# A change to a kernel

A Trainium2 kernel in raw Bass. Each change is traced through the code before it is run; then its result is given, and at the end why.

## The inputs

The reference program's inputs, by name, type and shape:

~~~text
x: float32 [6250, 64]
src: int32 [206250]
dst: int32 [206250]
edge_attr_4: float32 [206250, 4]
L0_gnn_WM: float32 [4, 128, 64]
L0_gnn_bM: float32 [4, 64]
L0_gnn_WU: float32 [4, 1216, 64]
L0_gnn_bU: float32 [4, 64]
L0_gnn_gamma_t: float32 [4, 64]
L0_gnn_beta_t: float32 [4, 64]
L0_gnn_Wmix: float32 [4, 64, 64]
L0_gnn_bmix: float32 [4, 64]
L0_gnn_gamma_o: float32 [4, 64]
L0_gnn_beta_o: float32 [4, 64]
~~~

## The kernel

This version passes the check below. Parts that the changes do not touch are left out, as marked.

~~~python
import math
from contextlib import ExitStack
import concourse.bass as bass
from concourse import mybir
F32, I32, BF16 = mybir.dt.float32, mybir.dt.int32, mybir.dt.bfloat16
ALU = mybir.AluOpType
ACT = mybir.ActivationFunctionType
AX = mybir.AxisListType
ds = bass.ds
P = 128
N = 6250
E = 206250
D = 64
LAYERS = 4
AGGS = 6
DELTA = 2.5
EPS = 1e-5
TILES = -(-N // P)
TT = TILES + 1
HALF = TT // 2
DUMMY = TILES
LAST = N - (TILES - 1) * P
FC = HALF * P
VALID = ((HALF - 1) * P + LAST, (HALF - 1) * P)
BLOCK = 550
BLOCKS = E // BLOCK
SEARCHES = TILES + 1
ROUND = 64
WIN_STEP, WIN = 16, ROUND + 16
WINDOWS = E // WIN_STEP + 1
WIN_DIRECT = (E - WIN) // WIN_STEP + 1
TAIL0 = WIN_DIRECT * WIN_STEP
TAIL_REAL = E - TAIL0
TAIL = (WINDOWS - WIN_DIRECT - 1) * WIN_STEP + WIN
GROUP, SLOTS = 7, 3
BODY = GROUP * SLOTS
ITERS = -(-(ROUND + -(-E // P)) // BODY)
COLS = ITERS * BODY
FLATC = COLS + ROUND
COUNTING = max(ROUND + 2, ITERS)
BIG_TILES = -(-(E // (ROUND + 1)) // P)
BIG_GROUP = 4
BINS = ROUND + 2
BT = BINS * TILES
SCAN_CHUNKS = 7
SCAN = BT // SCAN_CHUNKS
PAY = D + 4
HUGE = 3.0e38
WIDE = 4 * P
FULL = VALID[1] // WIDE
A_AB, A_U, A_U0, A_MIX, A_BM, A_COL = 0, 128, 704, 768, 832, 896
A_ALL = A_COL + 6
NU = 3 * AGGS // 2
W_AB, W_U0, W_MIX, W_BM, W_COL, W_U = 0, 256, 384, 512, 576, 582
W_ALL = W_U + (2 * NU + 1) * D
C_BMIX, C_GT, C_BT, C_GO, C_BO, C_BU = (W_COL + i for i in range(6))
PAIRS = [(5, 0), (1, 2), (4, 3)]
def build(nc, x, src, dst, WM, bM, WU, bU, gamma_t, beta_t, Wmix, bmix, gamma_o, beta_o, out):
    assert E == BLOCKS * BLOCK and BLOCKS <= 512
    assert BT == SCAN * SCAN_CHUNKS and SCAN <= 512 and VALID[1] == FULL * WIDE
    windows = nc.dram_tensor("windows", (WINDOWS, WIN), I32).ap()
    pos_d = nc.dram_tensor("pos_d", (TILES * P, PAY), F32).ap()
    table = nc.dram_tensor("table", (TILES * P, 2 * D), F32).ap()
    with ExitStack() as ctx:
        def sb(name, shape, dt=F32):
            return ctx.enter_context(nc.sbuf_tensor(name, shape, dt))
        def sem(name):
            return ctx.enter_context(nc.semaphore(name))
# ... lines 69 to 73 left out
        tiny = sb("tiny", [P, 1])
        epsc = sb("epsc", [P, 1])
        weights = sb("weights", [P, LAYERS + 1, A_ALL])
        W = sb("W", [P, W_ALL])
        flat = sb("flat", [P, 3, FLATC], I32)
        colo = sb("colo", [1, TT], I32)
        nid = sb("nid", [P, TILES], I32)
        rank_i = sb("rank_i", [P, TILES], I32)
        scal = sb("scal", [P, 8, TT])
        DEG, RDEN, HAS, AMP, ATT, TMP0, TMP1, LEN = (scal[:, k, :] for k in range(8))
        XP = sb("XP", [P, TILES, PAY])
        acc = sb("acc", [P, 2, TT, 2 * D])
        SS, MM = acc[:, 0, :, :], acc[:, 1, :, :]
        MS = sb("MS", [P, TT, 2 * D])
        B = sb("B", [P, TT, D])
        hT = sb("hT", [P, FC])
        HU = sb("HU", [P, TT, D])
        HUT = sb("HUT", [P, FC])
# ... lines 92 to 94 left out
        SM = sb("SM", [P, 2 * D])
        QM = sb("QM", [P, 2 * D])
        XB = sb("XB", [P, 3 * D])
        MMH = sb("MMH", [P, 2 * D])
        VS = sb("VS", [P, 2 * D])
        negid = sb("negid", [P, P])
        ident = D3[:, 0:P]
        WS = sb("WS", [P, P])
        sums_u = sb("sums_u", [P, HALF])
        sums_o = sb("sums_o", [P, FULL + 1])
        col = sb("col", [P, 16])
        Z = MS[:, :, :].rearrange("p t f -> p (t f)")[:, 0:FC]
        OT = MS[:, :, :].rearrange("p t f -> p (t f)")[:, FC:2 * FC]
        AGT = MS[:, 0:9, :].rearrange("p (c s) n -> p c (s n)", c=3)
        JUNK = HU[:, :, :].rearrange("p t f -> p (t f)")
        bank = [ctx.enter_context(nc.psum_tensor(f"bank{i}", [P, 512], F32)) for i in range(8)]
# ... lines 111 to 116 left out
        LT = sb("LT", [64, 1])
        LT2 = sb("LT2", [P, 1])
        used = [0]
        def small(n, dt=F32, rows=P):
            used[0] += n
            assert used[0] <= FC
            v = HUT[0:rows, used[0] - n:used[0]]
            return v if dt == F32 else v.bitcast(dt)
        nd = small(SEARCHES)
        ndi = small(SEARCHES, I32)
        c1 = small(SEARCHES)
        c2 = small(SEARCHES)
        blki = small(SEARCHES, I32)
        rp = small(SEARCHES)
        key = small(TILES)
        binsi = small(COUNTING, I32)
        start_i = small(TILES, I32)
        win_i = small(TILES, I32)
        offb = small(4 * TILES, I32).rearrange("p (k t) -> p k t", k=4)
        body_k = small(COUNTING)
        tail_i = small(TAIL, I32, rows=1)
        flatHU = HU[:, :, :].rearrange("p t f -> p (t f)")
# ... lines 139 to 147 left out
        flatMS = MS[:, :, :].rearrange("p t f -> p (t f)")
# ... lines 149 to 152 left out
        shrug = B[:, :, :].rearrange("p t f -> p (t f)")[:, 0:10 * BLOCK // 2].bitcast(BF16).rearrange("p (s b) -> p s b", b=BLOCK)
        onehot = flatMS[:, 4096:4096 + BT // 2].bitcast(BF16)
        before = flatMS[:, 0:BT]
        pack = acc[:, :, :, :].rearrange("p a t f -> p (a t f)")[:, 0:TT * 3 * ROUND].bitcast(I32).rearrange("p (t w) -> p t w", w=3 * ROUND)
        past = HU[:, 0:TILES, :].bitcast(I32)
        pay = XP
        names = ("passed big_reset big_mx big_mx2 big_ready big_found big_rows kb_done big_v big_next big_added ld_x ld_w ld_smp smp_done smp_ps c1_done win_st tail_ld "
                 "pool_c dve_c c2_done hot_done ps1 ps1_used ps2 rank_done pos_ld win_ld lenT lt_done colps colo_done "
                 "packed flat_done turns_done its_c sc_pos xp_act h0_done h0_ps h0_ev v a "
                 "w_now w_rest a_ps b_ps b_done tab_ready tab_sc idx_ready added cls "
                 "tile_in v_ps var_done vs_done turned agt hu_ps hut_done mean_done sq_done var_sum fold_ps "
                 "aff1 ws_done zb_done leaky mix_ps z_done ot_done aff2 r_done h_next root fin_ps fin_ev fin_sc").split()
        S = {n: sem(n) for n in names}
        gat = [sem(f"gathered{i}") for i in range(SLOTS)]
        blk_s = [sem(f"block_found{i}") for i in range(7)]
        def wait(eng, s, value):
            eng.wait_ge(S[s] if isinstance(s, str) else s, value)
            if not isinstance(value, int):
                eng.sem_inc(S["passed"])
        def chained(eng, name):
            n = [0]
            def step(ins):
                n[0] += 1
                ins.then_inc(S[name], 1)
                eng.wait_ge(S[name], n[0])
            return step
# ... lines 179 to 181 left out
        BIG_STEPS = 17
        STEPS_ALL = 8
        h3 = hT[:, :].rearrange("p (j n) -> p j n", n=P)
# ... lines 185 to 189 left out
        steps = [slice(m * WIDE, min((m + 1) * WIDE, FC)) for m in range(FULL + 1)]
        def load_offsets(dve, c0):
            _, values = nc.values_load_multi_w_load_instructions(
                flat[0:1, 2, ds(c0, GROUP)], engines=[mybir.EngineType.DVE], min_val=0, max_val=DUMMY * 2 * D,
                skip_runtime_bounds_check_because="flat holds tile numbers up to DUMMY, times 2 * D")
            return values
        @block.sync
        def _(sp):
            with nc.allow_non_contiguous_dma(reason="one sample of each block"):
                sp.dma_start(samples_i[0:1, :], bass.AP(dst.tensor, 0, [[E, 1], [BLOCK, BLOCKS]])).then_inc(S["ld_smp"], 16)
            sp.wait_ge(S["dve_c"], 1)
            full = N // TILES
            sp.dma_start(pay[0:full, :, 0:D], x[0:full * TILES, :].rearrange("(p i) f -> p i f", i=TILES)).then_inc(S["ld_x"], 16)
            rest = N - full * TILES
            sp.dma_start(pay[full:full + 1, 0:rest, 0:D], x[full * TILES:N, :].rearrange("(p i) f -> p i f", p=1)).then_inc(S["ld_x"], 16)
            even = WIN_DIRECT // 16 * 16
            sp.dma_start(windows[0:even, :], bass.AP(src.tensor, 0, [[WIN_STEP, even], [1, WIN]])).then_inc(S["win_st"], 16)
            sp.dma_start(windows[even:WIN_DIRECT, :],
                         bass.AP(src.tensor, even * WIN_STEP, [[WIN_STEP, WIN_DIRECT - even], [1, WIN]])).then_inc(S["win_st"], 16)
            sp.dma_start(tail_i[0:1, 0:TAIL_REAL], src[TAIL0:E].rearrange("(p f) -> p f", p=1)).then_inc(S["tail_ld"], 16)
            sp.wait_ge(S["tail_ld"], 16)
            for i in range(WINDOWS - WIN_DIRECT):
                sp.dma_start(windows[WIN_DIRECT + i:WIN_DIRECT + i + 1, :],
                             tail_i[0:1, i * WIN_STEP:i * WIN_STEP + WIN]).then_inc(S["win_st"], 16)
            sp.wait_ge(S["sc_pos"], 16 * TILES)
            sp.dma_start(XP[:, :, :], pos_d.rearrange("(t p) f -> p t f", p=P)).then_inc(S["pos_ld"], 16)
            sp.wait_ge(S["fin_sc"], 16 * TILES)
        @block.scalar
        def _(act):
            act.wait_ge(S["dve_c"], 1)
            for h in range(2):
                r = slice(64 * h, 64 * h + 64)
                w = weights[r, 0:LAYERS, :]
                act.dma_start(w[:, :, A_AB:A_AB + 64], WM[:, 0:64, :].rearrange("l k n -> k l n")).then_inc(S["ld_w"], 16)
                act.dma_start(w[:, :, A_AB + 64:A_AB + 128], WM[:, 64:128, :].rearrange("l k n -> k l n")).then_inc(S["ld_w"], 16)
                act.dma_start(w[:, :, A_U0:A_U0 + 64], WU[:, 0:64, :].rearrange("l k n -> k l n")).then_inc(S["ld_w"], 16)
                act.dma_start(w[:, :, A_MIX:A_MIX + 64], Wmix.rearrange("l k n -> k l n")).then_inc(S["ld_w"], 16)
                for c, pair in enumerate(PAIRS):
                    for s in range(3):
                        k0 = 64 + s * AGGS * D + pair[h] * D
                        o = A_U + c * 192 + s * 64
                        act.dma_start(w[:, :, o:o + 64], WU[:, k0:k0 + D, :].rearrange("l k n -> k l n")).then_inc(S["ld_w"], 16)
                with nc.allow_non_contiguous_dma(reason="one value per partition"):
                    for o, v in ((C_BMIX, bmix), (C_GT, gamma_t), (C_BT, beta_t), (C_GO, gamma_o), (C_BO, beta_o), (C_BU, bU)):
                        act.dma_start(w[:, :, A_COL - W_COL + o:A_COL - W_COL + o + 1], v.rearrange("l (k n) -> k l n", n=1)).then_inc(S["ld_w"], 16)
            act.dma_start(weights[:, 0:LAYERS, A_BM:A_BM + D], bass.AP(bM.tensor, 0, [[0, P], [D, LAYERS], [1, D]])).then_inc(S["ld_w"], 16)
            act.wait_ge(S["win_ld"], 1)
            nc.scalar.activation(TMP1, DEG, ACT.Ln, bias=onesf[:, 0:1]).then_inc(S["a"], 1)
            act.wait_ge(S["h0_done"], 1)
            nc.scalar.activation(c1[:, 0:TILES], c2[:, 0:TILES], ACT.Sqrt, bias=epsc[:, :], scale=1.0 / D).then_inc(S["a"], 1)
            for j in range(HALF):
                act.wait_ge(S["h0_ps"], j + 1)
                ins = nc.scalar.copy(hT[:, j * P:(j + 1) * P], bank[2 + j % 2][:, 0:P]).then_inc(S["h0_ev"], 1)
                if j % 4 == 3 or j == HALF - 1:
                    act.wait_ge(S["h0_ev"], j + 1)
                    act.sem_inc(S["h_next"])
            act.wait_ge(S["turns_done"], 1)
            with act.Fori(0, TT) as t:
                o = act.value_load(colo[0:1, ds(t, 1)], min_val=0, max_val=COLS)
                wait(act, "packed", t + 1)
                wait(act, "flat_done", t + 1)
                nc.scalar.copy(flat[:, :, ds(o, ROUND)],
                               pack[:, ds(t, 1), :].rearrange("p t (k j) -> p (t k) j", k=3)).then_inc(S["flat_done"], 1)
            its = act.value_load(turns[0:1, 0:1], min_val=1, max_val=ITERS)
            with act.Fori(0, LAYERS) as l:
                for m in range(FULL + 1):
                    t0, n = 8 * m, min(8, TT - 8 * m)
                    wait(act, "a_ps", l * (FULL + 1) + m + 1)
                    a3 = bank[5 + m % 2][:, 0:n * D].rearrange("p (t f) -> p t f", f=D)
                    nc.scalar.copy(MS[:, t0:t0 + n, 0:D], a3)
                    nc.scalar.activation(MS[:, t0:t0 + n, D:2 * D], a3, ACT.Square).then_inc(S["tab_ready"], 1)
                def tile(t):
                    k = l * TILES + t
                    at = ds(t, 1)
                    flat2 = lambda v: v[:, at, :].rearrange("p t f -> p (t f)")
                    end = act.value_load(colo[0:1, ds(t + 1, 1)], min_val=0, max_val=COLS)
                    wait(act, "added", l * its * BODY + end + 1)
                    s, q, b = sums[:, ds(t * (2 * D), D)], sums[:, ds(t * (2 * D) + D, D)], flat2(B)
                    nc.scalar.mul(QM[:, 0:D], q, RDEN[:, at])
                    nc.scalar.activation(QM[:, D:2 * D], s, ACT.Square, scale=RDEN[:, at])
                    nc.scalar.mul(XB[:, 0:D], b, DEG[:, at])
                    nc.scalar.mul(XB[:, D:2 * D], b, HAS[:, at])
                    nc.scalar.mul(XB[:, 2 * D:3 * D], b, HAS[:, at])
                    nc.scalar.mul(MMH[:, :], flat2(MM), HAS[:, at])
                    nc.scalar.mul(D3[:, P:2 * P], ident, AMP[:, at])
                    nc.scalar.mul(D3[:, 2 * P:3 * P], ident, ATT[:, at])
                    nc.scalar.copy(SM[:, 0:D], s)
                    nc.scalar.mul(SM[:, D:2 * D], s, RDEN[:, at]).then_inc(S["tile_in"], 1)
                    wait(act, "v_ps", k + 1)
                    nc.scalar.activation(VS[:, 0:D], bank[0][:, 0:D], ACT.Relu).then_inc(S["var_done"], 1)
                    wait(act, "var_done", k + 1)
                    nc.scalar.activation(VS[:, D:2 * D], VS[:, 0:D], ACT.Sqrt, bias=tiny[:, :]).then_inc(S["vs_done"], 1)
                    for c in range(3):
                        wait(act, "turned", 3 * k + c + 1)
                        nc.scalar.copy(AGT[:, c, :], bank[1 + c][:, 0:3 * P]).then_inc(S["agt"], 1)
# ... lines 285 to 295 left out
                def norm(n, src, scale2):
                    wait(act, "mean_done", l * 2 + n + 1)
                    nc.scalar.activation(JUNK[:, 0:VALID[1]], src[:, 0:VALID[1]], ACT.Square, bias=c_nmu,
                                         accum_out=c_sq[:, 0:1])
                    nc.scalar.activation(JUNK[0:64, rest], src[0:64, rest], ACT.Square, bias=c_nmu[0:64, :],
                                         accum_out=c_sq[0:64, 1:2]).then_inc(S["sq_done"], 1)
                    wait(act, "var_sum", l * 2 + n + 1)
                    nc.scalar.activation(c_std, c_var, ACT.Sqrt, bias=epsc[:, :], scale=scale2 / N).then_inc(S["root"], 1)
# ... lines 304 to 313 left out
        def _(pool):
# ... lines 315 to 338 left out
            for t in range(TILES):
                nc.gpsimd.indirect_dma_start(pack[:, t, 0:WIN], None, windows,
                                             bass.IndirectOffsetOnAxis(ap=win_i[:, t:t + 1], axis=0)).then_inc(blk_s[t // 7], 16)
            pool.wait_ge(S["turns_done"], 1)
            more = pool.value_load(extra[0:1, 0:1], min_val=0, max_val=E // ROUND)
            its = pool.value_load(turns[0:1, 0:1], min_val=1, max_val=ITERS)
            with pool.Fori(0, LAYERS) as l:
                for t in range(TILES):
                    if t % 8 == 0:
                        wait(pool, "tab_ready", l * (FULL + 1) + t // 8 + 1)
                    nc.gpsimd.indirect_dma_start(table, bass.IndirectOffsetOnAxis(ap=nid[:, t:t + 1], axis=0),
                                                 MS[:, t, :], None).then_inc(S["tab_sc"], 16)
                wait(pool, "tab_sc", l * (16 * TILES) + 16 * TILES)
# ... lines 352 to 364 left out
                            nc.gpsimd.inc_swdge_sem([S["big_found"], S["big_rows"]], [16, 16 * ROUND], mode="sub")
                            pool.sem_inc(S["big_reset"])
                    pool.sem_inc(S["passed"])
# ... lines 368 to 379 left out
        def _(dve):
            step = chained(dve, "v")
            def take_next_table_weights(l):
                now = weights[:, l:l + 1, :] if isinstance(l, int) else weights[:, ds(l, 1), :]
                now = now.rearrange("p l w -> p (l w)")
                for h in range(2):
                    r = slice(64 * h, 64 * h + 64)
                    nc.vector.tensor_copy(W[r, W_AB + 64 * h:W_AB + 64 * h + 64], now[r, A_AB:A_AB + D])
                    nc.vector.tensor_copy(W[r, W_AB + P + 64 * h:W_AB + P + 64 * h + 64], now[r, A_AB + D:A_AB + 2 * D])
                nc.vector.tensor_copy(W[:, W_BM:W_BM + D], now[:, A_BM:A_BM + D]).then_inc(S["w_now"], 1)
            nc.vector.memset(onesf[:, :], 1.0)
            nc.vector.memset(ones_bf[:, :], 1.0)
            nc.vector.memset(tiny[:, :], 1e-30)
            nc.vector.memset(epsc[:, :], EPS)
            nc.vector.memset(tail_i[0:1, :], 0)
            nc.vector.memset(W[:, :], 0.0)
            nc.vector.memset(sums_u[:, :], 0.0)
            nc.vector.memset(sums_o[:, :], 0.0)
            nc.vector.memset(col[:, :], 0.0)
            nc.vector.memset(scal[:, :, :], 0.0)
            nc.vector.memset(flat[:, 0:2, :], 0)
            nc.vector.memset(flat[:, 2, :], DUMMY * 2 * D)
            nc.vector.memset(pack[:, DUMMY, 0:2 * ROUND], 0)
            nc.vector.memset(weights[:, LAYERS, :], 0.0)
            nc.vector.memset(pay[96:128, :, :], 0.0).then_inc(S["dve_c"], 1)
            dve.wait_ge(S["dve_c"], 1)
            nc.vector.nop().then_inc(S["flat_done"], 1)
            nc.vector.nop().then_inc(S["big_added"], 1)
            nc.vector.nop().then_inc(S["added"], 1)
            nc.vector.nop().then_inc(S["hut_done"], 1)
            dve.wait_ge(S["ld_smp"], 16)
            nc.vector.tensor_copy(samples[0:1, :], samples_i[0:1, :]).then_inc(S["smp_done"], 1)
            dve.wait_ge(S["pool_c"], 6)
            nc.vector.tensor_copy(binsf[:, :], binsi[:, :])
            nc.vector.tensor_scalar(below_bf[:, :], junk[:, 0:P], -1.0, None, ALU.mult)
            step(nc.vector.tensor_copy(nd[:, :], ndi[:, :]))
            nc.vector.tensor_scalar(negid[:, :], ident, -1.0, None, ALU.mult)
# ... lines 417 to 420 left out
            dve.wait_ge(S["smp_ps"], 1)
            for i in range(SEARCHES):
                ins = nc.vector.tensor_scalar(shrug[:, i % 10, 0:BLOCKS], bank[7][:, 0:BLOCKS], nd[:, i:i + 1], 0.0,
                                              ALU.is_lt, ALU.add, accum_out=c1[:, i:i + 1])
                if i % 10 == 9:
                    step(ins)
                    r = slice(i - 9, i + 1)
                    step(nc.vector.tensor_scalar(c1[:, r], c1[:, r], -1.0, 0.0, ALU.add, ALU.max))
                    nc.vector.tensor_copy(blki[:, r], c1[:, r]).then_inc(S["c1_done"], 1)
# ... lines 430 to 461 left out
            nc.vector.tensor_copy(rank_i[:, :], c2[:, 0:TILES]).then_inc(S["rank_done"], 1)
            dve.wait_ge(S["pos_ld"], 16)
            XC = XP[:, :, :].rearrange("p t f -> p f t")
            nc.vector.tensor_copy(DEG[:, 0:TILES], XC[:, D + 2, :])
# ... lines 466 to 471 left out
            x3 = XP[:, :, 0:D]
            h0 = B[:, 0:TILES, :]
            b3 = [P, TILES, D]
            mean, dev = c1[:, 0:TILES], c2[:, 0:TILES]
            sq3 = flatMS[:, 0:TILES * D].rearrange("p (t f) -> p t f", f=D)
            nc.vector.memset(B[:, TILES, :], 0.0)
            step(nc.vector.tensor_reduce(mean, x3, AX.X, ALU.add))
            step(nc.vector.tensor_scalar(mean, mean, 1.0 / D, None, ALU.mult))
            step(nc.vector.tensor_tensor(h0, x3, mean.unsqueeze(2).to_broadcast(b3), ALU.subtract))
            step(nc.vector.tensor_tensor(sq3, h0, h0, ALU.mult))
            nc.vector.tensor_reduce(dev, sq3, AX.X, ALU.add).then_inc(S["h0_done"], 1)
            dve.wait_ge(S["ld_w"], 16 * (2 * (4 + NU + 6) + 1))
            take_next_table_weights(0)
            dve.wait_ge(S["lenT"], 1)
            nc.vector.tensor_reduce(LT[0:TILES, :], bank[0][0:TILES, 0:P], AX.X, ALU.max).then_inc(S["lt_done"], 1)
            nc.vector.tensor_reduce(LT2[:, :], DEG, AX.X, ALU.max).then_inc(S["big_mx"], 1)
            dve.wait_ge(S["a"], 2)
            step(nc.vector.reciprocal(rp[:, 0:TILES], mean))
            step(nc.vector.tensor_tensor(h0, h0, rp[:, 0:TILES].unsqueeze(2).to_broadcast(b3), ALU.mult))
            nc.vector.tensor_scalar(B[:, :, :], B[:, :, :], 0.0, None, ALU.max).then_inc(S["h0_done"], 1)
            dve.wait_ge(S["big_mx2"], 1)
            step(nc.vector.tensor_reduce(LT2[0:1, :], bank[0][0:1, P:2 * P], AX.X, ALU.max))
            step(nc.vector.tensor_scalar(extra[0:1, :], LT2[0:1, :], -1.0, 0.0, ALU.add, ALU.max))
# ... lines 495 to 501 left out
            nc.vector.tensor_copy(turns[0:1, :], turns_f[0:1, :]).then_inc(S["turns_done"], 1)
# ... lines 503 to 527 left out
            nc.vector.tensor_copy(idx[:, :], flat[:, 0, 0:BODY]).then_inc(S["idx_ready"], SLOTS)
# ... lines 529 to 535 left out
                        def step(ins):
                            count[0] += 1
                            ins.then_inc(S["big_v"], 1)
                            wait(dve, "big_v", n * BIG_STEPS + count[0])
# ... lines 540 to 565 left out
                            nc.vector.tensor_copy(big_idx, nxt[:, ds(q * BIG_GROUP, BIG_GROUP)]).then_inc(S["big_next"], 1)
# ... lines 567 to 576 left out
                    nc.vector.tensor_scalar(kb[:, :], kb[:, :], float(ROUND), None, ALU.add).then_inc(S["kb_done"], 1)
# ... lines 578 to 581 left out
                def step(ins):
                    n_step[0] += 1
                    ins.then_inc(S["cls"], 1)
                    wait(dve, "cls", l * STEPS_ALL + n_step[0])
# ... lines 586 to 597 left out
                nc.vector.tensor_copy(W[:, W_COL:W_U], now[:, A_COL:A_ALL]).then_inc(S["w_rest"], 1)
# ... lines 599 to 620 left out
                def norm(n, parts, scale2, gam, bet):
                    wait(dve, "fold_ps", l * 5 + 2 * n + 1 + (n > 0))
                    step(nc.vector.tensor_reduce(c_sum, bank[7][:, 0:parts], AX.X, ALU.add))
                    nc.vector.tensor_scalar(c_nmu, c_sum, -1.0 / N, None, ALU.mult).then_inc(S["mean_done"], 1)
                    wait(dve, "fold_ps", l * 5 + 2 * n + 2 + (n > 0))
                    nc.vector.tensor_reduce(c_var, bank[7][:, 0:2], AX.X, ALU.add).then_inc(S["var_sum"], 1)
                    wait(dve, "root", l * 2 + n + 1)
                    step(nc.vector.reciprocal(c_rstd, c_std))
                    step(nc.vector.tensor_scalar(c_scale, c_rstd, W[:, gam:gam + 1], math.sqrt(scale2), ALU.mult, ALU.mult))
                    return nc.vector.scalar_tensor_tensor(c_bias, c_nmu, c_scale, W[:, bet:bet + 1], ALU.mult, ALU.add)
# ... lines 631 to 653 left out
                    nc.vector.tensor_tensor(hT[:, r], OT[:, r], hT[:, r], ALU.add).then_inc(S["h_next"], 1)
# ... lines 655 to 661 left out
        def _(pe):
            pe.wait_ge(S["smp_done"], 1)
            pe.wait_ge(S["dve_c"], 1)
            nc.tensor.matmul(bank[7][:, 0:BLOCKS], onesf[0:1, 0:P], samples[0:1, :], start=True, stop=True).then_inc(S["smp_ps"], 1)
            pe.wait_ge(S["hot_done"], 1)
            for k in range(SCAN_CHUNKS):
                nc.tensor.matmul(bank[k][:, 0:SCAN], ones_bf[:, :], onehot[:, k * SCAN:(k + 1) * SCAN],
                                 start=True, stop=True).then_inc(S["ps1"], 1)
            for k in range(SCAN_CHUNKS):
                pe.wait_ge(S["ps1_used"], k + 1)
                nc.tensor.matmul(bank[k][:, 0:SCAN], below_bf[:, :], onehot[:, k * SCAN:(k + 1) * SCAN],
                                 start=True, stop=True).then_inc(S["ps2"], 1)
            pe.wait_ge(S["win_ld"], 1)
            nc.tensor.transpose(bank[0][0:TILES, 0:P], LEN[:, 0:TILES], ident).then_inc(S["lenT"], 1)
            pe.wait_ge(S["lt_done"], 1)
            nc.tensor.matmul(bank[1][0:1, 0:TT], LT[0:TILES, :], prefix[0:TILES, :], start=True, stop=True).then_inc(S["colps"], 1)
            pe.wait_ge(S["big_mx"], 1)
            nc.tensor.transpose(bank[0][0:1, P:2 * P], LT2[:, :], ident).then_inc(S["big_mx2"], 1)
            pe.wait_ge(S["h0_done"], 2)
            for j in range(HALF):
                if j >= 2:
                    pe.wait_ge(S["h0_ev"], j - 1)
                nc.tensor.transpose(bank[2 + j % 2][:, 0:P], B[:, 2 * j:2 * j + 2, :], ident).then_inc(S["h0_ps"], 1)
            with pe.Fori(0, LAYERS) as l:
                def project(out_bank, w, ready, done):
                    for m, r in enumerate(steps):
                        if ready == "tab_ready":
                            wait(pe, "h_next", l * len(steps) + m + 1)
                        if m >= 2:
                            wait(pe, ready, l * (FULL + 1) + m - 1)
                        for j in range(r.start // P, r.stop // P):
                            o = (j % 4) * P
                            ins = nc.tensor.matmul(bank[out_bank + m % 2][:, o:o + P], h3[:, j, :], W[:, w:w + P], start=True, stop=True)
                        ins.then_inc(S[done], 1)
                wait(pe, "w_now", l + 1)
                project(5, W_AB, "tab_ready", "a_ps")
                project(1, W_AB + P, "b_done", "b_ps")
                wait(pe, "b_done", (l + 1) * (FULL + 1))
                wait(pe, "w_rest", l + 1)
                def tile(t, half, last):
                    k = l * TILES + t
                    wait(pe, "tile_in", k + 1)
                    nc.tensor.matmul(bank[0][:, 0:D], ident, QM[:, 0:D], start=True, stop=False)
                    nc.tensor.matmul(bank[0][:, 0:D], negid[:, :], QM[:, D:2 * D], start=False, stop=True).then_inc(S["v_ps"], 1)
                    nc.tensor.matmul(bank[1][:, 0:3 * P], SM[:, :], D3[:, :], start=True, stop=False)
                    nc.tensor.matmul(bank[1][:, 0:3 * P], XB[:, 0:2 * D], D3[:, :], start=False, stop=True).then_inc(S["turned"], 1)
                    nc.tensor.matmul(bank[2][:, 0:3 * P], MMH[:, :], D3[:, :], start=True, stop=False)
                    nc.tensor.matmul(bank[2][:, 0:3 * P], XB[:, D:3 * D], D3[:, :], start=False, stop=True).then_inc(S["turned"], 1)
                    wait(pe, "vs_done", k + 1)
                    nc.tensor.matmul(bank[3][:, 0:3 * P], VS[:, :], D3[:, :], start=True, stop=True).then_inc(S["turned"], 1)
                    for c in range(3):
                        wait(pe, "agt", 3 * k + c + 1)
                        for i in range(3):
                            w = W_U + (2 * (3 * c + i) + (1 - half)) * D
                            ins = nc.tensor.matmul(bank[4][:, 0:P], W[:, w:w + P], AGT[:, c, i * P:(i + 1) * P],
                                                   start=False, stop=last and c == 2 and i == 2)
                    if last:
                        ins.then_inc(S["hu_ps"], 1)
                def own(j):
                    nc.tensor.matmul(bank[4][:, 0:P], W[:, W_U0:W_U0 + P], hT[:, ds(j * P, P)], start=True, stop=False)
# ... lines 722 to 749 left out
_INS = ["x", "src", "dst", "WM", "bM", "WU", "bU", "gamma_t", "beta_t", "Wmix", "bmix", "gamma_o", "beta_o"]
def kernel(**inputs):
# ... lines 752 to 756 left out
    for name in _INS:
        a = np.ascontiguousarray(inputs[name if name in ("x", "src", "dst") else "L0_gnn_" + name])
        arrays[f"in_{name}"] = a
        args.append(nc.dram_tensor(f"in_{name}", a.shape, mybir.dt.from_np(a.dtype), kind="ExternalInput").ap())
    out = nc.dram_tensor("out_x", (N, D), F32, kind="ExternalOutput").ap()
# ... lines 762 to 765 left out
~~~

## The check

Each version is built for the chip and then run in the instruction-level simulator with its race detector on. The run must end, and the outputs must be finite and agree with the reference within bounds. A version can fail by a data race, a semaphore race, a deadlock, NaN or inf, wrong values, a read of memory that it has not written, or a refusal by the build. The simulator fills memory that was never written with NaN and refuses most reads of bytes that still belong to an earlier tile. The race detector takes semaphore waits and drains, with what follows from them, as order. Queue order serves between TensorE's matmuls and transposes, except in the row-tile case below; on another engine it does not order a compute instruction's write after an earlier compute instruction's read, whatever the distance. It also counts as data races, when nothing orders them, two engines on one PSUM bank and 32-partition quadrant, reads included; two matmuls from different row tiles of one tiling mode into one bank and quadrant; and two Pool instructions in which different Q7 cores both read or both write the same 16 partitions, the cores being counted from each operand's start partition. A wait on an engine's compute instruction covers its earlier compute instructions. Most reads of SBUF or PSUM bytes last written under another tensor's name are refused, padding included.

## Change 1, to the kernel above

~~~diff
--- before.py
+++ after.py
@@ -128,6 +128,7 @@
         c2 = small(SEARCHES)
         blki = small(SEARCHES, I32)
         rp = small(SEARCHES)
+        ndh = small(SEARCHES)
         key = small(TILES)
         binsi = small(COUNTING, I32)
         start_i = small(TILES, I32)
@@ -150,16 +151,18 @@
         samples = flatHU[0:1, BLOCKS:2 * BLOCKS]
         found = flatMS[:, 0:7 * BLOCK].rearrange("p (s b) -> p s b", b=BLOCK).bitcast(I32)
         junk = flatMS[:, 7 * BLOCK:7 * BLOCK + P]
-        shrug = B[:, :, :].rearrange("p t f -> p (t f)")[:, 0:10 * BLOCK // 2].bitcast(BF16).rearrange("p (s b) -> p s b", b=BLOCK)
+        flatB = B[:, :, :].rearrange("p t f -> p (t f)")
+        shrug = flatB[:, 0:10 * BLOCK // 2].bitcast(BF16).rearrange("p (s b) -> p s b", b=BLOCK)
+        signs = flatB[:, 5 * BLOCK:5 * BLOCK + BLOCKS].bitcast(BF16).rearrange("p (s b) -> p s b", s=2)
         onehot = flatMS[:, 4096:4096 + BT // 2].bitcast(BF16)
         before = flatMS[:, 0:BT]
         pack = acc[:, :, :, :].rearrange("p a t f -> p (a t f)")[:, 0:TT * 3 * ROUND].bitcast(I32).rearrange("p (t w) -> p t w", w=3 * ROUND)
         past = HU[:, 0:TILES, :].bitcast(I32)
         pay = XP
-        names = ("passed big_reset big_mx big_mx2 big_ready big_found big_rows kb_done big_v big_next big_added ld_x ld_w ld_smp smp_done smp_ps c1_done win_st tail_ld "
+        names = ("passed big_reset big_mx big_mx2 big_ready big_found big_rows kb_done big_v big_next big_added ld_x ld_w ld_smp smp_done smp_ps ndh_done c1_ps c1_done win_st tail_ld "
                  "pool_c dve_c c2_done hot_done ps1 ps1_used ps2 rank_done pos_ld win_ld lenT lt_done colps colo_done "
                  "packed flat_done turns_done its_c sc_pos xp_act h0_done h0_ps h0_ev v a "
-                 "w_now w_rest a_ps b_ps b_done tab_ready tab_sc idx_ready added cls "
+                 "w_now w_rest a_ps b_ps b_done tab_ready tab_first tab_sc idx_ready added cls "
                  "tile_in v_ps var_done vs_done turned agt hu_ps hut_done mean_done sq_done var_sum fold_ps "
                  "aff1 ws_done zb_done leaky mix_ps z_done ot_done aff2 r_done h_next root fin_ps fin_ev fin_sc").split()
         S = {n: sem(n) for n in names}
@@ -202,6 +205,23 @@
             sp.dma_start(pay[0:full, :, 0:D], x[0:full * TILES, :].rearrange("(p i) f -> p i f", i=TILES)).then_inc(S["ld_x"], 16)
             rest = N - full * TILES
             sp.dma_start(pay[full:full + 1, 0:rest, 0:D], x[full * TILES:N, :].rearrange("(p i) f -> p i f", p=1)).then_inc(S["ld_x"], 16)
+            for h in range(2):
+                r = slice(64 * h, 64 * h + 64)
+                w = weights[r, 0:LAYERS, :]
+                sp.dma_start(w[:, :, A_AB:A_AB + 64], WM[:, 0:64, :].rearrange("l k n -> k l n")).then_inc(S["ld_w"], 16)
+                sp.dma_start(w[:, :, A_AB + 64:A_AB + 128], WM[:, 64:128, :].rearrange("l k n -> k l n")).then_inc(S["ld_w"], 16)
+                sp.dma_start(w[:, :, A_U0:A_U0 + 64], WU[:, 0:64, :].rearrange("l k n -> k l n")).then_inc(S["ld_w"], 16)
+                sp.dma_start(w[:, :, A_MIX:A_MIX + 64], Wmix.rearrange("l k n -> k l n")).then_inc(S["ld_w"], 16)
+                for c, pair in enumerate(PAIRS):
+                    for s in range(3):
+                        k0 = 64 + s * AGGS * D + pair[h] * D
+                        o = A_U + c * 192 + s * 64
+                        sp.dma_start(w[:, :, o:o + 64], WU[:, k0:k0 + D, :].rearrange("l k n -> k l n")).then_inc(S["ld_w"], 16)
+                with nc.allow_non_contiguous_dma(reason="one value per partition"):
+                    for o, v in ((C_BMIX, bmix), (C_GT, gamma_t), (C_BT, beta_t), (C_GO, gamma_o), (C_BO, beta_o), (C_BU, bU)):
+                        sp.dma_start(w[:, :, A_COL - W_COL + o:A_COL - W_COL + o + 1], v.rearrange("l (k n) -> k l n", n=1)).then_inc(S["ld_w"], 16)
+            sp.dma_start(weights[:, 0:LAYERS, A_BM:A_BM + D], bass.AP(bM.tensor, 0, [[0, P], [D, LAYERS], [1, D]])).then_inc(S["ld_w"], 16)
+            sp.wait_ge(S["c2_done"], SEARCHES)
             even = WIN_DIRECT // 16 * 16
             sp.dma_start(windows[0:even, :], bass.AP(src.tensor, 0, [[WIN_STEP, even], [1, WIN]])).then_inc(S["win_st"], 16)
             sp.dma_start(windows[even:WIN_DIRECT, :],
@@ -211,38 +231,41 @@
             for i in range(WINDOWS - WIN_DIRECT):
                 sp.dma_start(windows[WIN_DIRECT + i:WIN_DIRECT + i + 1, :],
                              tail_i[0:1, i * WIN_STEP:i * WIN_STEP + WIN]).then_inc(S["win_st"], 16)
+            sp.wait_ge(S["tab_ready"], FULL + 1)
+            sp.dma_start(table.rearrange("(p i) f -> p i f", i=TILES), MS[:, 0:TILES, :]).then_inc(S["tab_first"], 16)
             sp.wait_ge(S["sc_pos"], 16 * TILES)
-            sp.dma_start(XP[:, :, :], pos_d.rearrange("(t p) f -> p t f", p=P)).then_inc(S["pos_ld"], 16)
+            sp.dma_start(XP[:, :, :], pos_d.rearrange("(p t) f -> p t f", t=TILES)).then_inc(S["pos_ld"], 16)
             sp.wait_ge(S["fin_sc"], 16 * TILES)
         @block.scalar
         def _(act):
-            act.wait_ge(S["dve_c"], 1)
-            for h in range(2):
-                r = slice(64 * h, 64 * h + 64)
-                w = weights[r, 0:LAYERS, :]
-                act.dma_start(w[:, :, A_AB:A_AB + 64], WM[:, 0:64, :].rearrange("l k n -> k l n")).then_inc(S["ld_w"], 16)
-                act.dma_start(w[:, :, A_AB + 64:A_AB + 128], WM[:, 64:128, :].rearrange("l k n -> k l n")).then_inc(S["ld_w"], 16)
-                act.dma_start(w[:, :, A_U0:A_U0 + 64], WU[:, 0:64, :].rearrange("l k n -> k l n")).then_inc(S["ld_w"], 16)
-                act.dma_start(w[:, :, A_MIX:A_MIX + 64], Wmix.rearrange("l k n -> k l n")).then_inc(S["ld_w"], 16)
-                for c, pair in enumerate(PAIRS):
-                    for s in range(3):
-                        k0 = 64 + s * AGGS * D + pair[h] * D
-                        o = A_U + c * 192 + s * 64
-                        act.dma_start(w[:, :, o:o + 64], WU[:, k0:k0 + D, :].rearrange("l k n -> k l n")).then_inc(S["ld_w"], 16)
-                with nc.allow_non_contiguous_dma(reason="one value per partition"):
-                    for o, v in ((C_BMIX, bmix), (C_GT, gamma_t), (C_BT, beta_t), (C_GO, gamma_o), (C_BO, beta_o), (C_BU, bU)):
-                        act.dma_start(w[:, :, A_COL - W_COL + o:A_COL - W_COL + o + 1], v.rearrange("l (k n) -> k l n", n=1)).then_inc(S["ld_w"], 16)
-            act.dma_start(weights[:, 0:LAYERS, A_BM:A_BM + D], bass.AP(bM.tensor, 0, [[0, P], [D, LAYERS], [1, D]])).then_inc(S["ld_w"], 16)
+            def to_features(turn):
+                act.wait_ge(S["h0_done"], 2 * turn + 1)
+                nc.scalar.activation(c1[:, 0:TILES], c2[:, 0:TILES], ACT.Sqrt, bias=epsc[:, :], scale=1.0 / D).then_inc(S["a"], 1)
+                for j in range(HALF):
+                    act.wait_ge(S["h0_ps"], turn * HALF + j + 1)
+                    nc.scalar.copy(hT[:, j * P:(j + 1) * P], bank[2 + j % 2][:, 0:P]).then_inc(S["h0_ev"], 1)
+                    if turn == 1 and (j % 4 == 3 or j == HALF - 1):
+                        act.wait_ge(S["h0_ev"], HALF + j + 1)
+                        act.sem_inc(S["h_next"])
+            def to_table(m, l):
+                t0, n = 8 * m, min(8, TT - 8 * m)
+                wait(act, "a_ps", l * (FULL + 1) + m + 1)
+                a3 = bank[5 + m % 2][:, 0:n * D].rearrange("p (t f) -> p t f", f=D)
+                nc.scalar.copy(MS[:, t0:t0 + n, 0:D], a3)
+                nc.scalar.activation(MS[:, t0:t0 + n, D:2 * D], a3, ACT.Square).then_inc(S["tab_ready"], 1)
+            act.wait_ge(S["smp_ps"], 1)
+            act.wait_ge(S["ndh_done"], 1)
+            for i in range(SEARCHES):
+                if i >= 2:
+                    act.wait_ge(S["c1_ps"], i - 1)
+                nc.scalar.activation(signs[:, i % 2, :], bank[7][:, 0:BLOCKS], ACT.Sign, bias=ndh[:, i:i + 1], scale=-1.0,
+                                     accum_out=c1[:, i:i + 1]).then_inc(S["c1_ps"], 1)
+            to_features(0)
+            for m in range(FULL + 1):
+                to_table(m, 0)
             act.wait_ge(S["win_ld"], 1)
             nc.scalar.activation(TMP1, DEG, ACT.Ln, bias=onesf[:, 0:1]).then_inc(S["a"], 1)
-            act.wait_ge(S["h0_done"], 1)
-            nc.scalar.activation(c1[:, 0:TILES], c2[:, 0:TILES], ACT.Sqrt, bias=epsc[:, :], scale=1.0 / D).then_inc(S["a"], 1)
-            for j in range(HALF):
-                act.wait_ge(S["h0_ps"], j + 1)
-                ins = nc.scalar.copy(hT[:, j * P:(j + 1) * P], bank[2 + j % 2][:, 0:P]).then_inc(S["h0_ev"], 1)
-                if j % 4 == 3 or j == HALF - 1:
-                    act.wait_ge(S["h0_ev"], j + 1)
-                    act.sem_inc(S["h_next"])
+            to_features(1)
             act.wait_ge(S["turns_done"], 1)
             with act.Fori(0, TT) as t:
                 o = act.value_load(colo[0:1, ds(t, 1)], min_val=0, max_val=COLS)
@@ -252,12 +275,9 @@
                                pack[:, ds(t, 1), :].rearrange("p t (k j) -> p (t k) j", k=3)).then_inc(S["flat_done"], 1)
             its = act.value_load(turns[0:1, 0:1], min_val=1, max_val=ITERS)
             with act.Fori(0, LAYERS) as l:
-                for m in range(FULL + 1):
-                    t0, n = 8 * m, min(8, TT - 8 * m)
-                    wait(act, "a_ps", l * (FULL + 1) + m + 1)
-                    a3 = bank[5 + m % 2][:, 0:n * D].rearrange("p (t f) -> p t f", f=D)
-                    nc.scalar.copy(MS[:, t0:t0 + n, 0:D], a3)
-                    nc.scalar.activation(MS[:, t0:t0 + n, D:2 * D], a3, ACT.Square).then_inc(S["tab_ready"], 1)
+                with act.If(l > 0):
+                    for m in range(FULL + 1):
+                        to_table(m, l)
                 def tile(t):
                     k = l * TILES + t
                     at = ds(t, 1)
@@ -342,13 +362,15 @@
             pool.wait_ge(S["turns_done"], 1)
             more = pool.value_load(extra[0:1, 0:1], min_val=0, max_val=E // ROUND)
             its = pool.value_load(turns[0:1, 0:1], min_val=1, max_val=ITERS)
+            pool.wait_ge(S["tab_first"], 16)
             with pool.Fori(0, LAYERS) as l:
-                for t in range(TILES):
-                    if t % 8 == 0:
-                        wait(pool, "tab_ready", l * (FULL + 1) + t // 8 + 1)
-                    nc.gpsimd.indirect_dma_start(table, bass.IndirectOffsetOnAxis(ap=nid[:, t:t + 1], axis=0),
-                                                 MS[:, t, :], None).then_inc(S["tab_sc"], 16)
-                wait(pool, "tab_sc", l * (16 * TILES) + 16 * TILES)
+                with pool.If(l > 0):
+                    for t in range(TILES):
+                        if t % 8 == 0:
+                            wait(pool, "tab_ready", l * (FULL + 1) + t // 8 + 1)
+                        nc.gpsimd.indirect_dma_start(table, bass.IndirectOffsetOnAxis(ap=nid[:, t:t + 1], axis=0),
+                                                     MS[:, t, :], None).then_inc(S["tab_sc"], 16)
+                    wait(pool, "tab_sc", l * (16 * TILES))
                 with pool.If(more > 0):
                     with pool.Fori(0, more) as k:
                         with pool.Fori(0, BIG_TILES) as t:
@@ -387,46 +409,66 @@
                     nc.vector.tensor_copy(W[r, W_AB + 64 * h:W_AB + 64 * h + 64], now[r, A_AB:A_AB + D])
                     nc.vector.tensor_copy(W[r, W_AB + P + 64 * h:W_AB + P + 64 * h + 64], now[r, A_AB + D:A_AB + 2 * D])
                 nc.vector.tensor_copy(W[:, W_BM:W_BM + D], now[:, A_BM:A_BM + D]).then_inc(S["w_now"], 1)
+            def clear():
+                nc.vector.memset(tiny[:, :], 1e-30)
+                nc.vector.memset(epsc[:, :], EPS)
+                nc.vector.memset(W[:, :], 0.0)
+                nc.vector.memset(sums_u[:, :], 0.0)
+                nc.vector.memset(sums_o[:, :], 0.0)
+                nc.vector.memset(col[:, :], 0.0)
+                nc.vector.memset(scal[:, :, :], 0.0)
+                nc.vector.memset(flat[:, 0:2, :], 0)
+                nc.vector.memset(flat[:, 2, :], DUMMY * 2 * D)
+                nc.vector.memset(pack[:, DUMMY, 0:2 * ROUND], 0)
+                step(nc.vector.memset(weights[:, LAYERS, :], 0.0))
+                nc.vector.nop().then_inc(S["flat_done"], 1)
+                nc.vector.nop().then_inc(S["big_added"], 1)
+                nc.vector.nop().then_inc(S["added"], 1)
+                nc.vector.nop().then_inc(S["hut_done"], 1)
+            def layer_norm(turn):
+                x3 = XP[:, :, 0:D]
+                h0 = B[:, 0:TILES, :]
+                b3 = [P, TILES, D]
+                mean, dev = c1[:, 0:TILES], c2[:, 0:TILES]
+                sq3 = flatMS[:, 0:TILES * D] if turn == 0 else flatHU[:, 0:TILES * D]
+                sq3 = sq3.rearrange("p (t f) -> p t f", f=D)
+                step(nc.vector.tensor_reduce(mean, x3, AX.X, ALU.add))
+                step(nc.vector.tensor_scalar(mean, mean, 1.0 / D, None, ALU.mult))
+                if turn == 0:
+                    nc.vector.memset(B[:, TILES, :], 0.0)
+                else:
+                    dve.wait_ge(S["h0_ev"], HALF)
+                step(nc.vector.tensor_tensor(h0, x3, mean.unsqueeze(2).to_broadcast(b3), ALU.subtract))
+                step(nc.vector.tensor_tensor(sq3, h0, h0, ALU.mult))
+                nc.vector.tensor_reduce(dev, sq3, AX.X, ALU.add).then_inc(S["h0_done"], 1)
+                dve.wait_ge(S["a"], 2 * turn + 1)
+                step(nc.vector.reciprocal(rp[:, 0:TILES], mean))
+                step(nc.vector.tensor_tensor(h0, h0, rp[:, 0:TILES].unsqueeze(2).to_broadcast(b3), ALU.mult))
+                nc.vector.tensor_scalar(B[:, :, :], B[:, :, :], 0.0, None, ALU.max).then_inc(S["h0_done"], 1)
             nc.vector.memset(onesf[:, :], 1.0)
+            nc.vector.memset(c1[:, :], 0.0)
             nc.vector.memset(ones_bf[:, :], 1.0)
-            nc.vector.memset(tiny[:, :], 1e-30)
-            nc.vector.memset(epsc[:, :], EPS)
-            nc.vector.memset(tail_i[0:1, :], 0)
-            nc.vector.memset(W[:, :], 0.0)
-            nc.vector.memset(sums_u[:, :], 0.0)
-            nc.vector.memset(sums_o[:, :], 0.0)
-            nc.vector.memset(col[:, :], 0.0)
-            nc.vector.memset(scal[:, :, :], 0.0)
-            nc.vector.memset(flat[:, 0:2, :], 0)
-            nc.vector.memset(flat[:, 2, :], DUMMY * 2 * D)
-            nc.vector.memset(pack[:, DUMMY, 0:2 * ROUND], 0)
-            nc.vector.memset(weights[:, LAYERS, :], 0.0)
             nc.vector.memset(pay[96:128, :, :], 0.0).then_inc(S["dve_c"], 1)
-            dve.wait_ge(S["dve_c"], 1)
-            nc.vector.nop().then_inc(S["flat_done"], 1)
-            nc.vector.nop().then_inc(S["big_added"], 1)
-            nc.vector.nop().then_inc(S["added"], 1)
-            nc.vector.nop().then_inc(S["hut_done"], 1)
             dve.wait_ge(S["ld_smp"], 16)
             nc.vector.tensor_copy(samples[0:1, :], samples_i[0:1, :]).then_inc(S["smp_done"], 1)
             dve.wait_ge(S["pool_c"], 6)
             nc.vector.tensor_copy(binsf[:, :], binsi[:, :])
             nc.vector.tensor_scalar(below_bf[:, :], junk[:, 0:P], -1.0, None, ALU.mult)
             step(nc.vector.tensor_copy(nd[:, :], ndi[:, :]))
+            nc.vector.tensor_scalar(ndh[:, :], nd[:, :], -0.5, None, ALU.add).then_inc(S["ndh_done"], 1)
             nc.vector.tensor_scalar(negid[:, :], ident, -1.0, None, ALU.mult)
             nc.vector.tensor_copy(fold[:, 0:64], ident[:, 0:64])
             step(nc.vector.tensor_copy(fold[:, 64:128], ident[:, 64:128]))
             nc.vector.tensor_tensor(fold[:, 0:64], ident[:, 0:64], ident[:, 64:128], ALU.add)
             step(nc.vector.tensor_tensor(fold[:, 64:128], ident[:, 0:64], ident[:, 64:128], ALU.add))
-            dve.wait_ge(S["smp_ps"], 1)
-            for i in range(SEARCHES):
-                ins = nc.vector.tensor_scalar(shrug[:, i % 10, 0:BLOCKS], bank[7][:, 0:BLOCKS], nd[:, i:i + 1], 0.0,
-                                              ALU.is_lt, ALU.add, accum_out=c1[:, i:i + 1])
-                if i % 10 == 9:
-                    step(ins)
-                    r = slice(i - 9, i + 1)
-                    step(nc.vector.tensor_scalar(c1[:, r], c1[:, r], -1.0, 0.0, ALU.add, ALU.max))
-                    nc.vector.tensor_copy(blki[:, r], c1[:, r]).then_inc(S["c1_done"], 1)
+            for g in range(SEARCHES // 10):
+                dve.wait_ge(S["c1_ps"], 10 * g + 10)
+                r = slice(10 * g, 10 * g + 10)
+                step(nc.vector.tensor_scalar(c1[:, r], c1[:, r], 0.5, 0.5 * BLOCKS - 1.0, ALU.mult, ALU.add))
+                step(nc.vector.tensor_scalar(c1[:, r], c1[:, r], 0.0, None, ALU.max))
+                nc.vector.tensor_copy(blki[:, r], c1[:, r]).then_inc(S["c1_done"], 1)
+                if g == 1:
+                    clear()
             for i in range(SEARCHES):
                 dve.wait_ge(blk_s[i % 7], 16 * (i // 7 + 1))
                 if i >= 10:
@@ -459,7 +501,13 @@
                 step(nc.vector.tensor_tensor(before[:, r], before[:, r], bank[k][:, 0:SCAN], ALU.add))
             step(nc.vector.tensor_tensor(before, before, onehot, ALU.mult))
             step(nc.vector.tensor_reduce(c2[:, 0:TILES], before.rearrange("p (c i) -> p i c", i=TILES), AX.X, ALU.add))
-            nc.vector.tensor_copy(rank_i[:, :], c2[:, 0:TILES]).then_inc(S["rank_done"], 1)
+            step(nc.vector.tensor_copy(rank_i[:, :], c2[:, 0:TILES]))
+            nc.vector.tensor_scalar(start_i[:, :], rank_i[:, :], P.bit_length() - 1, None, ALU.arith_shift_right)
+            step(nc.vector.tensor_scalar(win_i[:, :], rank_i[:, :], P - 1, None, ALU.bitwise_and))
+            nc.vector.scalar_tensor_tensor(rank_i[:, :], win_i[:, :], float(TILES), start_i[:, :], ALU.mult, ALU.add).then_inc(S["rank_done"], 1)
+            dve.wait_ge(S["ld_w"], 16 * (2 * (4 + NU + 6) + 1))
+            take_next_table_weights(0)
+            layer_norm(0)
             dve.wait_ge(S["pos_ld"], 16)
             XC = XP[:, :, :].rearrange("p t f -> p f t")
             nc.vector.tensor_copy(DEG[:, 0:TILES], XC[:, D + 2, :])
@@ -469,26 +517,10 @@
             for k in range(4):
                 nc.vector.tensor_scalar(offb[:, k, :], start_i[:, :], 8 >> k, None, ALU.bitwise_and)
             nc.vector.tensor_copy(nid[:, :], XC[:, D, :])
-            x3 = XP[:, :, 0:D]
-            h0 = B[:, 0:TILES, :]
-            b3 = [P, TILES, D]
-            mean, dev = c1[:, 0:TILES], c2[:, 0:TILES]
-            sq3 = flatMS[:, 0:TILES * D].rearrange("p (t f) -> p t f", f=D)
-            nc.vector.memset(B[:, TILES, :], 0.0)
-            step(nc.vector.tensor_reduce(mean, x3, AX.X, ALU.add))
-            step(nc.vector.tensor_scalar(mean, mean, 1.0 / D, None, ALU.mult))
-            step(nc.vector.tensor_tensor(h0, x3, mean.unsqueeze(2).to_broadcast(b3), ALU.subtract))
-            step(nc.vector.tensor_tensor(sq3, h0, h0, ALU.mult))
-            nc.vector.tensor_reduce(dev, sq3, AX.X, ALU.add).then_inc(S["h0_done"], 1)
-            dve.wait_ge(S["ld_w"], 16 * (2 * (4 + NU + 6) + 1))
-            take_next_table_weights(0)
+            layer_norm(1)
             dve.wait_ge(S["lenT"], 1)
             nc.vector.tensor_reduce(LT[0:TILES, :], bank[0][0:TILES, 0:P], AX.X, ALU.max).then_inc(S["lt_done"], 1)
             nc.vector.tensor_reduce(LT2[:, :], DEG, AX.X, ALU.max).then_inc(S["big_mx"], 1)
-            dve.wait_ge(S["a"], 2)
-            step(nc.vector.reciprocal(rp[:, 0:TILES], mean))
-            step(nc.vector.tensor_tensor(h0, h0, rp[:, 0:TILES].unsqueeze(2).to_broadcast(b3), ALU.mult))
-            nc.vector.tensor_scalar(B[:, :, :], B[:, :, :], 0.0, None, ALU.max).then_inc(S["h0_done"], 1)
             dve.wait_ge(S["big_mx2"], 1)
             step(nc.vector.tensor_reduce(LT2[0:1, :], bank[0][0:1, P:2 * P], AX.X, ALU.max))
             step(nc.vector.tensor_scalar(extra[0:1, :], LT2[0:1, :], -1.0, 0.0, ALU.add, ALU.max))
@@ -660,6 +692,18 @@
                                         XPx[:, 2 * j:2 * j + n, :], ALU.add).then_inc(S["fin_ev"], 1)
         @block.tensor
         def _(pe):
+            def to_features(turn):
+                pe.wait_ge(S["h0_done"], 2 * turn + 2)
+                for j in range(HALF):
+                    if turn or j >= 2:
+                        pe.wait_ge(S["h0_ev"], turn * HALF + j - 1)
+                    nc.tensor.transpose(bank[2 + j % 2][:, 0:P], B[:, 2 * j:2 * j + 2, :], ident).then_inc(S["h0_ps"], 1)
+            def project(m, out_bank, w, done):
+                r = steps[m]
+                for j in range(r.start // P, r.stop // P):
+                    o = (j % 4) * P
+                    ins = nc.tensor.matmul(bank[out_bank + m % 2][:, o:o + P], h3[:, j, :], W[:, w:w + P], start=True, stop=True)
+                ins.then_inc(S[done], 1)
             pe.wait_ge(S["smp_done"], 1)
             pe.wait_ge(S["dve_c"], 1)
             nc.tensor.matmul(bank[7][:, 0:BLOCKS], onesf[0:1, 0:P], samples[0:1, :], start=True, stop=True).then_inc(S["smp_ps"], 1)
@@ -671,31 +715,32 @@
                 pe.wait_ge(S["ps1_used"], k + 1)
                 nc.tensor.matmul(bank[k][:, 0:SCAN], below_bf[:, :], onehot[:, k * SCAN:(k + 1) * SCAN],
                                  start=True, stop=True).then_inc(S["ps2"], 1)
+            to_features(0)
+            for m, r in enumerate(steps):
+                pe.wait_ge(S["h0_ev"], r.stop // P)
+                if m >= 2:
+                    pe.wait_ge(S["tab_ready"], m - 1)
+                project(m, 5, W_AB, "a_ps")
             pe.wait_ge(S["win_ld"], 1)
             nc.tensor.transpose(bank[0][0:TILES, 0:P], LEN[:, 0:TILES], ident).then_inc(S["lenT"], 1)
             pe.wait_ge(S["lt_done"], 1)
             nc.tensor.matmul(bank[1][0:1, 0:TT], LT[0:TILES, :], prefix[0:TILES, :], start=True, stop=True).then_inc(S["colps"], 1)
             pe.wait_ge(S["big_mx"], 1)
             nc.tensor.transpose(bank[0][0:1, P:2 * P], LT2[:, :], ident).then_inc(S["big_mx2"], 1)
-            pe.wait_ge(S["h0_done"], 2)
-            for j in range(HALF):
-                if j >= 2:
-                    pe.wait_ge(S["h0_ev"], j - 1)
-                nc.tensor.transpose(bank[2 + j % 2][:, 0:P], B[:, 2 * j:2 * j + 2, :], ident).then_inc(S["h0_ps"], 1)
+            to_features(1)
             with pe.Fori(0, LAYERS) as l:
-                def project(out_bank, w, ready, done):
-                    for m, r in enumerate(steps):
-                        if ready == "tab_ready":
-                            wait(pe, "h_next", l * len(steps) + m + 1)
+                wait(pe, "w_now", l + 1)
+                with pe.If(l > 0):
+                    for m in range(FULL + 1):
+                        wait(pe, "h_next", l * len(steps) + m + 1)
                         if m >= 2:
-                            wait(pe, ready, l * (FULL + 1) + m - 1)
-                        for j in range(r.start // P, r.stop // P):
-                            o = (j % 4) * P
-                            ins = nc.tensor.matmul(bank[out_bank + m % 2][:, o:o + P], h3[:, j, :], W[:, w:w + P], start=True, stop=True)
-                        ins.then_inc(S[done], 1)
-                wait(pe, "w_now", l + 1)
-                project(5, W_AB, "tab_ready", "a_ps")
-                project(1, W_AB + P, "b_done", "b_ps")
+                            wait(pe, "tab_ready", l * (FULL + 1) + m - 1)
+                        project(m, 5, W_AB, "a_ps")
+                for m in range(FULL + 1):
+                    wait(pe, "h_next", l * len(steps) + m + 1)
+                    if m >= 2:
+                        wait(pe, "b_done", l * (FULL + 1) + m - 1)
+                    project(m, 1, W_AB + P, "b_ps")
                 wait(pe, "b_done", (l + 1) * (FULL + 1))
                 wait(pe, "w_rest", l + 1)
                 def tile(t, half, last):
~~~

### Trace

1. Hunks, in order.
- `ndh = small(SEARCHES)` adds 50 columns in `HUT`.
- `flatB`, `shrug` and `signs` are views of `B`. New semaphores are `ndh_done`, `c1_ps` and `tab_first`.
- sync: the weight loads move here. The `windows` stores now wait for `c2_done`. A direct store `table <- MS` signals `tab_first`. `pos_d` is read as `(p t)`.
- scalar: `to_features(turn)` and `to_table(m, l)` are new. ACT does the first search by `Sign`. Turn 0 and the layer-0 table precede `win_ld`; in the loop the table code sits under `If(l > 0)`.
- Pool: waits for `tab_first`. The scatter is under `If(l > 0)`, and the `tab_sc` target is lowered by one layer.
- vector: `clear()` and `layer_norm(turn)` are new. `tail_i`'s memset is gone. The rank is remapped.
- PE: `to_features(0)` and seven projections into banks 5 and 6 come before the loop, then `to_features(1)`. In the loop the A projection is under `If(l > 0)` and the B projection, banks 1 and 2, is unconditional.

2. Constants: TILES=49, TT=50, HALF=25, FC=3200, FULL=6, seven steps (stops 4, 8, ..., 24, 25 in units of P). `signs` occupies flatB columns 2750 to 3125, inside 3200, and splits as 2 × 375 bf16. `shrug` ends at 2750, so the two are disjoint.

3. Is the `Sign` count the same number? `ndh` = nd − 0.5, and the activation gives sign(nd − 0.5 − sample), +1 exactly when sample < nd for integers. The sum is 2c − 375, and `0.5, 0.5 * BLOCKS - 1.0` gives c − 1, clamped at 0. It agrees with the old result. Slot reuse: search i waits for `c1_ps` ≥ i − 1, which is search i − 2 finished. DVE waits for 10, 20, ..., 50. Closed.

4. Does moving the clears break a first reader? `clear()` runs after group 1 and ends in `step(...)`, so the four nops follow completion. `epsc` is first read by ACT after `h0_done`, and `W` is filled later by `take_next_table_weights(0)`. The weight DMAs touch layers 0 to 3, the memset only row LAYERS. Closed for the printed readers.

5. Who writes `tail_i` now? WIN_DIRECT=12886, TAIL0=206176, TAIL_REAL=74, TAIL=144. The load writes columns 0 to 73. The stores `tail_i[0:1, i * WIN_STEP:i * WIN_STEP + WIN]` read columns up to 143. The removed memset was the only printed writer of 74 to 143, and `clear()` lacks it. These are int32 bytes, and later masking is in omitted lines, so whether the simulator stops here is not settled by the printed code. It remains a possible G fault.

6. Does DVE know that `x` has landed in `XP` at `layer_norm(0)`? It reads `XP[:, :, 0:D]` after waiting on `ld_w`. The `ld_x` loads were issued earlier on the same SP queue, but the Trainium skill's DMA page says that completion is not FIFO per issuing engine. The only printed waits before it are on other semaphores; an `ld_x` wait may lie in the omitted lines. Possible race, left open.

7. Does the rank remap match? rank >> 7 is the tile and rank & 127 the partition; row = partition·49 + tile, read back by `(p t) f -> p t f`. The step on `win_i` covers the `start_i` instruction before it. The direct table store writes row p·49 + i, which is the original node number under the `pay` load. Closed.

8. Do the semaphore totals hold? `a`: Sqrt gives 1, Ln 2, Sqrt 3, and DVE waits for 1 and then 3. `h0_done` reaches 2, then 4. `h0_ev` reaches 25, then 50. `tab_ready` reaches 7 before the loop, and at l=1 ACT raises it to 14. `tab_sc` at l=1 is 784 = 16·49·1. `h_next` gets seven increments in turn 1 only. No cycle shows: turn 0 needs neither `pos_ld` nor `win_ld`.

9. Is turn 1 safe on `B` and `hT`? DVE waits `h0_ev` ≥ 25 before rewriting `B`. ACT rewrites `hT` after `to_table` consumed all seven `a_ps`, so PE's pre-loop projections are finished. Closed.

10. Banks 2 and 3 in turn 1. PE waits `turn * HALF + j - 1`: j=0 needs 24, j=1 needs 25, j=12 needs 36, j=23 needs 47, j=24 needs 48. Count 48 means ACT has copied turn-1 tiles 0 to 22. After the last transpose, PE therefore has no evidence about copies 23 (bank 3) and 24 (bank 2).

11. What does PE wait for next at l=0? `wait(pe, "w_now", l + 1)` needs 1, already met since `take_next_table_weights(0)`. `with pe.If(l > 0)` is skipped. Then B projection m=0 waits `h_next` ≥ 1 and writes bank 1. m=1 waits `h_next` ≥ 2 and, since `if m >= 2` is false, nothing else. `project(m, 1, W_AB + P, "b_ps")` at m=1 writes `bank[1 + 1]`, bank 2, columns 0 to 511.

12. Which copies does `h_next` ≥ 2 cover? ACT increments it after j=3 and j=7, so only tiles 0 to 7. The copy of j=24, `bank[2 + j % 2]` = bank 2, columns 0 to 127, is followed by increment 7. Only m=6 waits for 7, after m=1 has been issued. Does another edge cover it? `h0_ev` stops at 48 on PE, and copy 24 is the 50th. The m=0 and m=1 waits name nothing later from ACT. Nothing orders the bank-2 matmul after ACT's read.

13. Did the earlier shape have that order? There the A projection ran at l=0 too and its m=6 waited `h_next` ≥ 7 before any B matmul; skipping it removes that edge. The Trainium skill's PSUM page counts a TensorE write against a ScalarE read in one bank and quadrant as a collision, with no hardware stall. Here even the columns overlap.

14. PE order between transpose j=24 and the matmul is queue order, which serves between TensorE instructions; it says nothing of ACT's read. The missing edge holds on every schedule.

15. Ranking: the bank-2 matmul against the last `hT` copy at layer 0 is certain from printed lines. The `ld_x` question would be the same class. The unwritten `tail_i` columns are the main rival. The expected result is a data race report, with the PSUM bank 2 conflict as its firmest case.

Verdict before the run: it fails with a data race (chance of passing: 4 in 100).

### Result

The version read memory that it had not written, or went out of bounds.

~~~text
RuntimeError: Attempt to read data for sbuf tensor HUT (id: 26) accessed memory that's partially uninitialized
~~~

## Trying a fix

Step 5 found it: `tail_i` lies in the message's `HUT`, and columns 74 to 143 lost their only printed writer. Its memset returns before `dve_c`. Waits also close step 6, steps 10 to 12, and likely the left-out read of `colps` in bank 1.

~~~diff
--- before.py
+++ after.py
@@ -449,4 +449,5 @@
             nc.vector.memset(c1[:, :], 0.0)
             nc.vector.memset(ones_bf[:, :], 1.0)
+            nc.vector.memset(tail_i[0:1, :], 0)
             nc.vector.memset(pay[96:128, :, :], 0.0).then_inc(S["dve_c"], 1)
             dve.wait_ge(S["ld_smp"], 16)
@@ -508,4 +509,5 @@
             dve.wait_ge(S["ld_w"], 16 * (2 * (4 + NU + 6) + 1))
             take_next_table_weights(0)
+            dve.wait_ge(S["ld_x"], 32)
             layer_norm(0)
             dve.wait_ge(S["pos_ld"], 16)
@@ -729,4 +731,6 @@
             nc.tensor.transpose(bank[0][0:1, P:2 * P], LT2[:, :], ident).then_inc(S["big_mx2"], 1)
             to_features(1)
+            pe.wait_ge(S["turns_done"], 1)
+            pe.wait_ge(S["h_next"], FULL + 1)
             with pe.Fori(0, LAYERS) as l:
                 wait(pe, "w_now", l + 1)
~~~

The memset precedes the `dve_c` increment that SP awaits before loading `tail_i`, so all five tail stores read written bytes. `h_next` at 7 follows the last bank 2 copy, and `turns_done` likely follows the bank 1 read. Both increments come without any matmul of the loop, so no cycle shows; `ld_x` totals 32. The remaining risk lies in left-out lines: the count of `c2_done`, and other users of `HU` and `MS`. Chance of passing: 70 in 100.

The patched version passed the check.

The pass confirms step 5's cause. It cures the read but, with all hunks run together, does not show which of the three added waits the check needs; the patched version was not run on a chip. The `turns_done` and `ld_x` waits guess at left-out lines. Given up: layer 0's B projection overlapping work before `turns_done` and the later turn-1 copies into `hT`.

## Why change 1 failed

The deciding rule is the check's: a DMA's read of SBUF memory that was never written is refused, whatever later lines do with the values. Before the change, the vector block cleared all of `tail_i` ahead of `dve_c`, which SP awaited before the tail load, so the stores read zeros past the loaded part.

On a chip such a read would likely put stale words into the tail of `windows`; harm there is unclear (not run).

The trace in hindsight. Step 5 had the fault but called it unsettled because "later masking is in omitted lines". Masking is irrelevant: the check fails at the read itself, and the store DMA in the printed `@block.sync` code is that read.

Step 15 ranked it below the bank-2 race. Order was the other miss: the tail stores follow `c2_done` and the tail load on SP, while the bank-2 matmul comes after `to_features(1)`, whose `h0_done` count follows `pos_ld`, a load that SP issues after those stores.

Steps 10 to 13 stand on the printed lines, though no run reported that race. The patched version orders it: `pe.wait_ge(S["h_next"], FULL + 1)` waits for the last copy, as the A projection at m=6 did in the earlier kernel.

Step 11 did not ask who last read bank 1. The result of `colps` lies there, and the `tab_ready` waits of the skipped A projection had stood behind `turns_done`; that its reader comes before `turns_done` is likely, as those lines are left out. Whether change 1 had the race of step 6 stays open, since an omitted line may have ordered it; the added `ld_x` wait orders the printed loads either way.

To carry over. When a change moves a group of memsets into a helper, list each removed memset against the helper, and for a missing one compare the columns still written before each read, by an engine or a DMA, with the columns it reads. Rank such a read by where it stands in the run, whatever happens to the data afterwards.
